# A change to a kernel

A Trainium2 kernel in raw Bass for eight cores. Each change is traced through the code before it is run; then its result is given, and at the end why.

## The inputs

The reference program's inputs, by name, type and shape, before any split over the cores:

~~~text
L0_attn_x: float32 [4, 4096, 1024]
L0_attn_w_down_q: float32 [512, 1024]
L0_attn_w_down_kv: float32 [512, 1024]
L0_attn_w_up_q: float32 [1024, 512]
L0_attn_w_up_k: float32 [1024, 512]
L0_attn_w_up_v: float32 [1024, 512]
L0_attn_w_out: float32 [1024, 1024]
L0_attn_ln_scale: float32 [1024]
L0_attn_ln_bias: float32 [1024]
L0_ffn_attention_mask: float32 [4, 1, 4096, 4096]
L0_ffn_position_ids: int32 [4, 4096]
L0_ffn_router_w: float32 [1024, 1]
L0_ffn_router_b: float32 [1]
L0_ffn_wq: float32 [1024, 1024]
L0_ffn_wk: float32 [1024, 1024]
L0_ffn_wv: float32 [1024, 1024]
L0_ffn_wo: float32 [1024, 1024]
L0_ffn_w1: float32 [1024, 4096]
L0_ffn_w2: float32 [4096, 1024]
L0_ffn_ln1: float32 [1024]
L0_ffn_ln2: float32 [1024]
~~~

## The kernel

This version passes the check below. Parts that the changes do not touch are left out, as marked.

~~~python
import numpy as np
import ml_dtypes
import concourse.bass as bass
import concourse.mybir as mybir
from concourse.bass_core_rust import IndirectOffsetOnAxis
F32 = mybir.dt.float32
BF16 = mybir.dt.bfloat16
I32 = mybir.dt.int32
AF = mybir.ActivationFunctionType
ALU = mybir.AluOpType
AXX = mybir.AxisListType.X
C0G = 0.7978845608028654
C1G = C0G * 0.044715
PI = 3.141592653589793
TWO_PI = 2.0 * PI
S, SQ, D, C, F = 4096, 2048, 1024, 512, 4096
NP = 8
NT = S // 128
NQT = SQ // 128
NBLK = S // 512
NQB = SQ // 512
DC, CC = D // 128, C // 128
KSEL, KC = 512, 511
NKC = S // 128
NU = NP * NQB
NS = NU * NKC
HEAD = NBLK - 2
RING = 8
QUADS = NKC // 4
PROJ_PACE = 5
BIG = float(2 * S)
SHUF = [i ^ 1 for i in range(32)]
def host_constants(perm):
# ... lines 34 to 46 left out
    return {
# ... lines 48 to 59 left out
        "c_iota": np.tile(np.arange(KSEL, dtype=np.float32), (128, 1)),
    }
CONST_SPECS = [
# ... lines 63 to 68 left out
    def __init__(self):
        self.n = {}
        self.k = 0
        self.last = None
    def up(self, sem):
        self.n[sem.name] = self.n.get(sem.name, 0) + 1
        self.k += 1
        self.last = (sem, self.n[sem.name])
        return sem, 1
class Side:
    def __init__(self, head, ffn, proj, outp):
        self.head = head
        self.ffn, self.proj, self.outp = ffn, proj, outp
        self.pair, self.due, self.done = 0, [], -1
        self.left = {p: proj(p) for p in range(1, NP)}
        self.open = set(range(1, NP))
        self.ffn_open, self.spare = True, 0
        self.now, self.turns = 0, 0
        self.steps = self.run()
    def may(self):
        return self.turns * PROJ_PACE <= self.now % (NQB * NKC)
    def fill(self):
        if self.spare:
            self.spare -= 1
            return
        yield from self.units()
        p, n = self.pair + 1, 0
        if p in self.open and self.may():
            self.turns += 1
            for end in self.left[p]:
                n += 1
                yield
                if end:
                    break
            else:
                self.open.discard(p)
        if n:
            self.spare = n - 1
        else:
            yield
    def units(self):
        while self.due:
            u = self.due.pop(0)
            if u == NU - NQB:
                for _ in self.ffn:
                    yield
                self.ffn_open = False
            if u >= NU - NQB:
                yield from self.outp(u - (NU - NQB))
            self.done = u
    def run(self):
        for _ in self.head:
            yield
        while True:
            yield from self.units()
            ran = False
            for end in self.ffn:
                ran = True
                if end is None:
                    yield from self.fill()
                    continue
                yield
                if end:
                    break
            else:
                self.ffn_open = False
            for _ in range(1):
                yield from self.units()
                p = self.pair + 1
                if p in self.open and self.may():
                    self.turns += 1
                    for end in self.left[p]:
                        ran = True
                        yield
                        if end:
                            break
                    else:
                        self.open.discard(p)
            if not ran:
                yield
    def step(self, i):
        self.now = i
        u, kc = divmod(i, NKC)
        if kc == (20 if u == NU - NQB + 1 else 12) and u > 0:
            self.due.append(u - 1)
        next(self.steps)
        if i % (NQB * NKC) == NQB * NKC - 1:
            while self.pair + 1 in self.open:
                next(self.steps)
            self.pair += 1
            self.turns = 0
    def finish(self):
        self.due.append(NU - 1)
        while self.done < NU - 1:
            next(self.steps)
GATHER_STEPS = 16
MASK_STEPS = 24
POS_STEPS = 4
FINAL_STEPS = 29
BASE_AT = (15, 26)
BASE_OUT = (22, 31)
QUOT_AT = (5, 6, 8, 9, 11, 12)
X1_STEPS = 14
RMS_STEPS = 12
BASES = 2 * NQT
THR = 32
ROUNDS = 7
ROUND_STEPS = 8
NCONST = 4
NLATE = 8
SEMS = (
    "a_bh a_bt a_c a_ex a_fex a_fl a_h a_ht a_own a_r a_r1 a_rm a_sin a_th a_un a_zt dA0 dA1 dA2 dA3 dBS dBX "
    "dC dL1 dL2 dMA0 dMA1 dMK dMT0 dMT1 dMT2 dO0 dO1 dOT0 dOT1 dPB dPC dPS dPW dRB dRW dSG0 dSG1 dST dSTW dTB dUA "
    "dUB dUK0 dUK1 dW10 dW11 dW12 dW13 dW20 dW21 dWD dWQ dCL dWO dWS0 dWS1 dX0 dX1 dX2 dX3 dX4 "
    "dX5 dXB dXS0 dXS1 dY0 dY1 dY2 dY3 dZS dZX0 dZX1 dZX2 dZX3 g_nb g_own g_vt p_al p_av p_c p_oh p_sc p_tp p_turn "
    "p_vb v_b v_b2 v_bs v_dig v_fo v_fr v_g v_gw v_hn v_idx v_mt v_mv v_nh v_oh v_ot v_own v_pr "
    "v_rm v_rope v_sc v_st v_tab v_tk v_turn v_u v_vb v_w v_wa v_y v_z ").split()
def build_program():
    nc = bass.Bass("TRN2", target_bir_lowering=False, dynamic_dma_scratch_size=8192)
    def ein(name, shape, dt=F32):
        return nc.dram_tensor(name, shape, dt, kind="ExternalInput").ap()
    def eout(name, shape, dt=F32):
        return nc.dram_tensor(name, shape, dt, kind="ExternalOutput").ap()
    x_in = ein("x", [S, D])
    m_in = ein("m", [4 * S, S // 4])
    pos_in = ein("pos", [128, NT], I32)
    wdq_t = ein("wdq_t", [D, C]); wdkv_t = ein("wdkv_t", [D, C])
    wuq_t = ein("wuq_t", [C, D]); wuk_t = ein("wuk_t", [C, D]); wuv_t = ein("wuv_t", [C, D])
    wo_t = ein("wo_t", [D, D])
    g2_in = ein("g2", [128, DC]); b2_in = ein("b2", [128, DC])
    rw_in = ein("rw", [D]); rb_in = ein("rb", [1])
    fwq = ein("fwq", [D, D]); fwk = ein("fwk", [D, D]); fwv = ein("fwv", [D, D]); fwo = ein("fwo", [D, D])
    fw1 = ein("fw1", [D, F]); fw2 = ein("fw2", [F, D])
    ln1_in = ein("ln1", [D]); ln2_in = ein("ln2", [D])
    cst = {nm: ein(nm, sh, dt) for nm, sh, dt in CONST_SPECS}
    y_out = eout("y", [SQ, D])
    o_scr = eout("o_scr", [NP, 128, SQ], BF16)
    sg_scr = eout("sg_scr", [SQ, D])
    a_scr = eout("a_scr", [SQ, D])
    st_scr = eout("st_scr", [S, 8])
    pos_scr = eout("pos_scr", [KSEL])
    mt_scr = eout("mt_scr", [S, KSEL])
    wuq_b = eout("wuq_b", [C, D], BF16); wuk_b = eout("wuk_b", [C, D], BF16); wuv_b = eout("wuv_b", [C, D], BF16)
    wo_b = eout("wo_b", [D, D], BF16)
    def sb(name, shape, dt):
        return nc.alloc_sbuf_tensor(name, shape, dt).ap()
    ckv = sb("ckv", [128, CC, S], BF16)
    cq = sb("cq", [128, CC, SQ], BF16)
    ctab = sb("ctab", [128, S], BF16)
    stab = sb("stab", [128, S], BF16)
    kt = sb("kt", [128, 2, S], BF16)
    vt = sb("vt", [128, 2, NKC, 192], BF16)
    qt = sb("qt", [128, 2, SQ], BF16)
    pt = sb("pt", [128, RING, 1024], BF16)
    r_q = sb("r_q", [128, 512], BF16)
    r_s = sb("r_s", [128, 512], BF16)
    osa = sb("osa", [128, 512], F32)
    osb = sb("osb", [128, 512], F32)
    den = sb("den", [128, 512], F32)
    dinv = sb("dinv", [128, 16], F32)
    dswp = sb("dswp", [128, 16], F32)
    bx = sb("bx", [128, 512], F32)
    bs = sb("bs", [128, 512], F32)
    rln, r12, nmr, w_pm = (den[:, NT * k:NT * k + NT] for k in range(4))
    bn = den[:, 128:152].rearrange("p (a c) -> p a c", a=2)
    tok, pos = osb[:, 0:NT].bitcast(I32), osb[:, NT:2 * NT].bitcast(I32)
    bxo = bx.bitcast(BF16)[:, 0:512]
    ots = sb("ots", [128, 512], BF16)
    wk = sb("wk", [128, 2, CC, 128], BF16)
    wq = sb("wq", [128, 2, CC, 128], BF16)
    wv = sb("wv", [128, 2, CC, 128], BF16)
    idbf = sb("idbf", [128, 128], BF16)
    upper = sb("upper", [128, 128], BF16)
    ones = sb("ones", [128, 128], BF16)
    kpad = sb("kpad", [128, 64], BF16)
    before = sb("before", [32, 32], BF16)
    small = sb("small", [128, 7], F32)
    g2c = sb("g2c", [128, DC], F32)
    b2c = sb("b2c", [128, DC], F32)
    b2bf = sb("b2bf", [128, DC], BF16)
    vb = sb("vb", [128, 2 * CC], F32)
    rbc = sb("rbc", [128, 1], F32)
    mv = sb("mv", [128, NT, 2], F32)
    w_all = sb("w_all", [128, NT], F32)
    r1 = sb("r1", [128, NT], F32)
    r13 = sb("r13", [128, NT], F32)
    r1h = sb("r1h", [128, NT], F32)
    nmh = sb("nmh", [128, NT], F32)
    tk = sb("tk", [128, 16], F32)
    tokhl = sb("tokhl", [128, 2 * NT + 1], BF16)
    self_ = sb("self_", [128, 8], F32)
    padc = sb("padc", [128, 1], F32)
    selc = sb("selc", [128, 8], I32)
    selh = sb("selh", [128, 16], I32)
    stc = sb("stc", [128, 4, 8], F32)
    rm = sb("rm", [128, 4, 3], F32)
    FKB = 66
    FA = sb("FA", [128, FKB * 512], BF16)
    def fb(kb, n):
        return FA[:, int(kb * 512):int(kb * 512) + n]
    def ff(kb, n):
        return FA[:, int(kb * 512):int(kb * 512) + 2 * n].bitcast(F32)
    def fi(kb, n):
        return FA[:, int(kb * 512):int(kb * 512) + 2 * n].bitcast(I32)
    xb = [ff(kb, D) for kb in (0, 4, 8, 12, 56, 60)]
    hb_ = [fb(16 + 2 * j, D) for j in range(2)]
    ht = [fb(20 + 8 * j, DC * 512).rearrange("p (c t) -> p c t", c=DC) for j in range(2)]
# ... lines 276 to 330 left out
    PS = nc.alloc_psum_tensor("PS", [128, 2048], F32).ap()
    PA = nc.alloc_psum_tensor("PA", [128, 512], F32).ap()
    PB = nc.alloc_psum_tensor("PB", [128, 512], F32).ap()
    PG = nc.alloc_psum_tensor("PG", [128, 1024], F32).ap()
# ... lines 335 to 337 left out
    def s_bank(i):
        return PS[:, (i % 2) * 1024:(i % 2) * 1024 + 1024]
    def o_buf(u):
        return bxo if u > NU - NQB and u % 2 else ots
    def unit(u):
        return u // NQB, u % NQB
    sem = {n: nc.alloc_semaphore(n) for n in SEMS}
    TURN, ROPE, AT = {}, {}, {}
    def c_turns(b):
        return 0 if b < 0 else 4 * (b + 1) + 4 * min(b + 1, NQB)
    def downs(b, j):
        if b == 0:
            return ([(0, 0), (0, 1), (0, 2), (0, 3)], [], [(1, 0), (1, 1)], [(1, 2), (1, 3)])[j]
        return [(0, j), (1, j)] if b < NQB else [(0, j)]
    def tensor_prog(e):
        t = Count()
        ropes = [0]
        def bank(key=None):
            k = t.k
            if k >= 2:
                e.wait_ge(sem["v_turn"], k - 1)
            if key is not None:
                TURN[key] = k + 1
            return gb[k % 2]
        def rope_key(key):
            ropes[0] += 1
            ROPE[key] = ropes[0]
        def k_turn(p, tb):
            b = bank()
            rope_key(("k", p, tb))
            for cc in range(CC):
                m = e.matmul(b, wk[:, p % 2, cc, :], ckv[:, cc, tb * 512:(tb + 1) * 512], start=(cc == 0), stop=(cc == CC - 1))
                if cc == 1:
                    yield False
            m.then_inc(*t.up(sem["p_turn"]))
            yield True
        def q_turn(p, tb):
            b = bank()
            rope_key(("q", p, tb))
            for cc in range(CC):
                m = e.matmul(b, wq[:, p % 2, cc, :], cq[:, cc, tb * 512:(tb + 1) * 512], start=(cc == 0), stop=(cc == CC - 1))
                if cc == 1:
                    yield False
            m.then_inc(*t.up(sem["p_turn"]))
            yield True
        def v_turn(p, n):
            b = bank(("v", p, n))
            for h in range(4):
                tile = 4 * n + h
                for cc in range(CC):
                    m = e.matmul(b[:, h * 128:(h + 1) * 128], ckv[:, cc, tile * 128:(tile + 1) * 128], wv[:, p % 2, cc, :],
                                 start=(cc == 0), stop=(cc == CC - 1))
                if h == 1:
                    yield False
            m.then_inc(*t.up(sem["p_turn"]))
            yield True
        def proj(p):
            if p == 1:
                e.wait_ge(sem["dUB"], 48)
            else:
                e.wait_ge(sem[f"dUK{p % 2}"], 48 * (p // 2))
            for tb in range(NBLK):
                yield from k_turn(p, tb)
            for tb in range(NQB):
                yield from q_turn(p, tb)
            for n in range(NBLK):
                yield from v_turn(p, n)
        def outp(qb):
            e.wait_ge(sem["dWO"], 16)
            e.wait_ge(sem[f"dOT{qb % 2}"], 16 * (qb // 2 + 1))
            e.wait_ge(sem["v_ot"], NU - NQB + qb + 1)
            for c in range(4):
                for hb in range(2):
# ... lines 411 to 418 left out
        def ffn():
# ... lines 420 to 523 left out
            for fp in range(NP):
# ... lines 525 to 540 left out
                for kc in range(4):
                    e.wait_ge(sem["a_fex"], 4 * fp + kc + 1)
                    for h in range(2):
                        m = e.matmul(b[64 * h:64 * h + 64, :], fv[:, kc, fp * 128 + 64 * h:fp * 128 + 64 * h + 64], fp_[:, kc, h * 512:(h + 1) * 512],
# ... lines 545 to 548 left out
                yield True
                b = bank(("den", fp))
                for kc in range(4):
                    for h in range(2):
# ... lines 553 to 617 left out
        def head():
            for b2 in range(HEAD, NBLK):
                yield from k_turn(0, b2)
                yield from v_turn(0, b2)
        def transposes(it):
            e.wait_ge(sem["a_h"], it + 1)
            if it >= 2:
                e.wait_ge(sem["a_ht"], it - 1)
            if it == 0:
                e.wait_ge(sem["dC"], 16 * NCONST)
            for dc in range(DC):
                m = e.transpose(tpb[it % 2][:, dc * 128:(dc + 1) * 128], hb_[it % 2][:, dc * 128:(dc + 1) * 128], idbf)
            m.then_inc(sem["p_tp"], 1)
        def bias_products(row):
            e.wait_ge(sem["a_un"], row + 1)
            e.wait_ge(sem["v_b2"], 1)
            for cs in range(CC):
                for dc in range(DC):
                    m = e.matmul(gb[1][:, 4 * row + cs:4 * row + cs + 1], (ukv, uq)[row][:, dc, cs * 128:(cs + 1) * 128], b2bf[:, dc:dc + 1],
                                 start=(dc == 0), stop=(dc == DC - 1))
            m.then_inc(sem["p_vb"], 1)
        nc_ = 0
        for it in range(NT + 4):
# ... lines 641 to 646 left out
            if 0 <= b1 < NBLK:
                e.wait_ge(sem["a_ht"], 4 * (b1 + 1))
                for row, o in downs(b1, j):
                    if nc_ in (0, 4):
                        e.wait_ge(sem["v_gw"], 1 + nc_ // 4)
                    if nc_ >= 4:
                        e.wait_ge(sem["a_c"], nc_ - 3)
                    for dc in range(DC):
                        m = e.matmul(cb[nc_ % 4], (wdkv, wdq)[row][:, dc, o * 128:(o + 1) * 128], ht[b1 % 2][:, dc, :], start=(dc == 0), stop=(dc == DC - 1))
# ... lines 656 to 662 left out
            if 0 <= b2 < HEAD:
                e.wait_ge(sem["a_c"], c_turns(b2))
                if b2 + j == 0:
                    e.wait_ge(sem["dUA"], 48)
# ... lines 667 to 676 left out
        side = Side(head(), ffn(), proj, outp)
        e.wait_ge(sem["a_ht"], NT)
        e.wait_ge(sem["a_c"], c_turns(NBLK - 1))
        e.wait_ge(sem["g_vt"], 1)
        e.wait_ge(sem["dCL"], 16 * NLATE)
# ... lines 682 to 702 left out
    def tensor_scores(e, i):
# ... lines 704 to 709 left out
        if i >= 2:
            e.wait_ge(sem["a_ex"], i - 1)
        sb_ = s_bank(i)
        for h in range(2):
# ... lines 714 to 716 left out
    def tensor_av(e, q, cross):
# ... lines 718 to 721 left out
        else:
            e.wait_ge(sem["a_ex"], 4 * q + 4)
            if q:
                e.wait_ge(sem["p_av"], q)
            if kc == 0 and u > 0:
                e.wait_ge(sem["a_fl"], u)
            if qb == 0:
                e.wait_ge(sem["v_turn"], TURN[("v", p, kc // 4)])
# ... lines 730 to 736 left out
    def vector_prog(e):
# ... lines 738 to 742 left out
        def turn():
            e.wait_ge(sem["p_turn"], t.k + 1)
            return gb[t.k % 2]
        def own():
            e.wait_ge(*c.last)
        def rope(cos, sin, dst):
            b = turn()
            if not ropes[0]:
                e.wait_ge(sem["dTB"], 32)
            if ropes[0]:
                e.wait_ge(sem["v_rope"], ropes[0])
            if frope[0]:
                e.wait_ge(sem["v_fr"], frope[0])
            e.tensor_copy(r_q, b).then_inc(*t.up(sem["v_turn"]))
            e.wait_ge(sem["v_turn"], t.k)
            e.stream_shuffle(r_s.bitcast(I32), r_q.bitcast(I32), SHUF).then_inc(*c.up(sem["v_own"]))
            e.tensor_tensor(dst, r_q, cos, ALU.mult).then_inc(*c.up(sem["v_own"]))
            own()
            e.tensor_tensor(r_s, r_s, sin, ALU.mult).then_inc(*c.up(sem["v_own"]))
            own()
            e.tensor_tensor(dst, dst, r_s, ALU.add).then_inc(sem["v_rope"], 1)
            ropes[0] += 1
        def ffn_rope(dst, fp):
            b = turn()
            e.wait_ge(sem["v_rope"], ropes[0])
            if frope[0]:
                e.wait_ge(sem["v_fr"], frope[0])
            if fp >= 2:
                e.wait_ge(sem["v_fo"], fp - 1)
            e.tensor_copy(r_q, b).then_inc(*t.up(sem["v_turn"]))
            e.wait_ge(sem["v_turn"], t.k)
            e.stream_shuffle(r_s.bitcast(I32), r_q.bitcast(I32), SHUF).then_inc(*c.up(sem["v_own"]))
            e.tensor_tensor(fot, r_q, fcos, ALU.mult).then_inc(*c.up(sem["v_own"]))
            own()
            e.tensor_tensor(rtmp, r_s, fsin, ALU.mult).then_inc(*c.up(sem["v_own"]))
            own()
            e.tensor_tensor(dst, fot, rtmp, ALU.add).then_inc(sem["v_fr"], 1)
            frope[0] += 1
        def k_turn(p, tb):
            yield False
            rope(ctab[:, tb * 512:(tb + 1) * 512], stab[:, tb * 512:(tb + 1) * 512], kt[:, p % 2, tb * 512:(tb + 1) * 512])
            yield True
        def q_turn(p, tb):
            yield False
            rope(ctab[:, tb * 512:(tb + 1) * 512], stab[:, tb * 512:(tb + 1) * 512], qt[:, p % 2, tb * 512:(tb + 1) * 512])
            yield True
        def v_turn(p, n):
            yield False
            b = turn().rearrange("p (t a d) -> p t a d", t=4, a=2)
            if n == 0 and p >= 2:
                e.wait_ge(sem["p_av"], QUADS * NQB * (p - 1))
            to = vt[:, p % 2, 4 * n:4 * n + 4, :].rearrange("p t (a d) -> p t a d", a=3)
            e.tensor_copy(to[:, :, 0:3:2, :], b).then_inc(*t.up(sem["v_turn"]))
            yield True
        def proj(p):
            for tb in range(NBLK):
                yield from k_turn(p, tb)
            for tb in range(NQB):
                yield from q_turn(p, tb)
            for n in range(NBLK):
                yield from v_turn(p, n)
        def head():
            for b2 in range(HEAD, NBLK):
                yield from k_turn(0, b2)
                yield from v_turn(0, b2)
        def quotient(u, k):
            if k == 0:
                e.wait_ge(sem["a_fl"], u + 1)
                e.wait_ge(sem["v_b"], min(BASES, 2 * u + 2))
                e.transpose(den[64:128, :], osa[64:128, :]).then_inc(*c.up(sem["v_own"]))
            elif k == 1:
                e.transpose(den[0:64, :], osb[0:64, :]).then_inc(*c.up(sem["v_own"]))
            elif k == 2:
                own()
                e.reciprocal(dinv[64:128, :], den[64:128, 0:512:32]).then_inc(*c.up(sem["v_own"]))
                e.reciprocal(dinv[0:64, :], den[0:64, 0:512:32]).then_inc(*c.up(sem["v_own"]))
                own()
                e.tensor_copy(dswp[0:64, :], dinv[64:128, :]).then_inc(*c.up(sem["v_own"]))
                e.tensor_copy(dswp[64:128, :], dinv[0:64, :]).then_inc(*c.up(sem["v_own"]))
            elif k == 3:
                own()
                e.transpose(den.rearrange("p (b j) -> p b j", j=32), dswp.unsqueeze(2).broadcast_to([128, 16, 32])).then_inc(*c.up(sem["v_own"]))
            elif k == 4:
                if 1 <= u <= NU - NQB:
                    e.wait_ge(sem[f"dO{(u - 1) % 2}"], 16 * ((u - 1) // 2 + 1))
                if u == NU - NQB + 1:
                    e.wait_ge(sem["dBS"], 32 * BASES)
                if u >= NU - NQB + 2:
                    e.wait_ge(sem["p_turn"], TURN[("op", u - (NU - NQB) - 2, 3, 1)])
                own()
                e.tensor_tensor(o_buf(u)[0:64, :], osa[0:64, :], den[0:64, :], ALU.mult).then_inc(*c.up(sem["v_own"]))
            elif k == 5:
                e.tensor_tensor(o_buf(u)[64:128, :], osb[64:128, :], den[64:128, :], ALU.mult).then_inc(sem["v_ot"], 1)
        def base(j, k):
            if k == 0:
                e.wait_ge(sem["a_bh"], j + 1)
                e.wait_ge(sem["a_bt"], j + 1)
                e.scalar_tensor_tensor(bs, bs, 1.0, den, ALU.add, ALU.mult).then_inc(sem["v_bs"], 1)
            elif k == 1:
                e.wait_ge(sem["v_bs"], 2 * j + 1)
                e.tensor_tensor(den, den, bs, ALU.mult).then_inc(sem["v_bs"], 1)
            elif k == 2:
                e.wait_ge(sem["v_bs"], 2 * j + 2)
                e.scalar_tensor_tensor(bx, den, 2.0, bx, ALU.mult, ALU.add).then_inc(sem["v_b"], 1)
        def outp(qb):
            for cc in range(4):
                n = qb * 4 + cc
                sg, a = sgt[n % 2], at[n % 4]
                for hb in range(2):
                    yield
                    yield
                    h = slice(hb * 512, hb * 512 + 512)
                    b = turn()
                    if hb == 0:
                        e.wait_ge(sem[f"dSG{n % 2}"], 16 * (n // 2 + 1))
                        e.wait_ge(sem[f"dA{n % 4}"], 16 * (n // 4 + 1))
                    e.tensor_tensor(sg[:, h], b, sg[:, h], ALU.mult).then_inc(*t.up(sem["v_turn"]))
                    e.wait_ge(sem["v_turn"], t.k)
                    e.tensor_tensor(a[:, h], sg[:, h], a[:, h], ALU.add).then_inc(sem["v_y"], 1)
                    yield
        def ffn():
            lo, hi, st, thr, cnt, tmp, pas, nd = (tk[:, k:k + 1] for k in range(8))
            e.wait_ge(sem["v_wa"], 1)
            e.wait_ge(sem["p_c"], c_turns(NBLK - 1))
            e.wait_ge(sem["dCL"], 16 * NLATE)
            e.tensor_copy(tokf, tok).then_inc(*c.up(sem["v_own"]))
            e.tensor_reduce(tmp, w_all, AXX, ALU.max, apply_absolute_value=True).then_inc(*c.up(sem["v_own"]))
            own()
            e.tensor_scalar(diag, idbf, tmp, None, ALU.mult).then_inc(sem["v_tk"], 1)
            yield None
            b = turn()
            e.tensor_reduce(tmp, b[:, 0:128], AXX, ALU.max).then_inc(*t.up(sem["v_turn"]))
            e.wait_ge(sem["v_turn"], t.k)
            e.tensor_scalar(hi, tmp, 1.01, 1e-30, ALU.mult, ALU.add).then_inc(*c.up(sem["v_own"]))
            own()
            e.tensor_scalar(lo, hi, -1.0, None, ALU.mult).then_inc(*c.up(sem["v_own"]))
            yield True
            for r in range(ROUNDS):
                own()
                e.tensor_tensor(st, hi, lo, ALU.subtract).then_inc(*c.up(sem["v_own"]))
                own()
                e.tensor_scalar(st, st, 1.0 / (THR + 1), None, ALU.mult).then_inc(*c.up(sem["v_own"]))
                own()
                e.tensor_scalar(thrs, iota[:, 1:THR + 1], st, lo, ALU.mult, ALU.add).then_inc(*c.up(sem["v_own"]))
                own()
                e.tensor_tensor(pas32, w_all.unsqueeze(1).broadcast_to([128, THR, NT]),
                                thrs.unsqueeze(2).broadcast_to([128, THR, NT]), ALU.is_ge).then_inc(*c.up(sem["v_own"]))
                yield None
                yield None
                own()
                e.tensor_reduce(flags, pas32, AXX, ALU.add).then_inc(*c.up(sem["v_own"]))
                own()
                e.tensor_copy(cntb, flags).then_inc(sem["v_tk"], 1)
                for _ in range(ROUND_STEPS - 2):
                    yield None
                b = turn()
                e.tensor_scalar(flags, b[:, 0:THR], float(KSEL), 0.0, ALU.is_ge, ALU.add, accum_out=pas).then_inc(*t.up(sem["v_turn"]))
                e.wait_ge(sem["v_turn"], t.k)
                e.tensor_scalar(tmp, pas, 1.0, None, ALU.add).then_inc(*c.up(sem["v_own"]))
                e.tensor_scalar(thr, pas, THR - 0.5, 1.0e30, ALU.is_ge, ALU.mult).then_inc(*c.up(sem["v_own"]))
                own()
                e.tensor_scalar(tmp, tmp, st, lo, ALU.mult, ALU.add).then_inc(*c.up(sem["v_own"]))
                own()
                e.tensor_tensor(tmp, tmp, thr, ALU.max).then_inc(*c.up(sem["v_own"]))
                own()
                e.tensor_tensor(hi, hi, tmp, ALU.min).then_inc(*c.up(sem["v_own"]))
                e.tensor_scalar(lo, pas, st, lo, ALU.mult, ALU.add).then_inc(*c.up(sem["v_own"]))
                yield True
            own()
            e.tensor_scalar(mhi, w_all, hi, None, ALU.is_ge).then_inc(*c.up(sem["v_own"]))
            e.tensor_scalar(mtmp, w_all, lo, None, ALU.is_ge).then_inc(*c.up(sem["v_own"]))
            own()
            e.tensor_tensor(mtie, mtmp, mhi, ALU.subtract).then_inc(sem["v_tk"], 1)
            for _ in range(3):
                yield None
            b = turn()
            e.tensor_copy(crep, b[0:32, 0:128]).then_inc(*c.up(sem["v_own"]))
            e.tensor_reduce(tmp, b[:, 256:288], AXX, ALU.add).then_inc(*t.up(sem["v_turn"]))
            e.wait_ge(sem["v_turn"], t.k)
            own()
            e.tensor_scalar(nd, tmp, -1.0, float(KC), ALU.mult, ALU.add).then_inc(sem["v_tk"], 1)
            yield True
            for _ in range(2):
                yield None
            b = turn()
            e.wait_ge(sem["v_tk"], ROUNDS + 3)
            e.tensor_scalar(mtmp, b[:, 0:32], nd, None, ALU.is_le).then_inc(*t.up(sem["v_turn"]))
            e.wait_ge(sem["v_turn"], t.k)
            e.tensor_tensor(mtmp, mtmp, mtie, ALU.mult).then_inc(*c.up(sem["v_own"]))
            own()
            e.tensor_tensor(msel, mtmp, mhi, ALU.add).then_inc(sem["v_tk"], 1)
# ... lines 934 to 948 left out
            e.tensor_tensor(rank, rank, msel, ALU.mult).then_inc(*c.up(sem["v_own"]))
            own()
            e.scalar_tensor_tensor(ridx, rank, float(KSEL), tokf, ALU.add, ALU.add).then_inc(*c.up(sem["v_own"]))
            yield True
            own()
            def onehot(it):
                if it >= 4:
                    e.wait_ge(sem["p_oh"], it - 3)
                e.tensor_scalar(oh[it % 4], iota, ridx[:, it:it + 1], None, ALU.is_equal).then_inc(sem["v_oh"], 1)
# ... lines 958 to 968 left out
                              b[0:2, :].rearrange("d (g k i) -> d g k i", g=4, k=4)[:, :, k, :]).then_inc(*c.up(sem["v_own"]))
# ... lines 970 to 980 left out
            e.tensor_scalar(self_[:, 3:8:4], self_[:, 3:8:4], padc, None, ALU.add).then_inc(*c.up(sem["v_own"]))
# ... lines 982 to 993 left out
                e.scalar_tensor_tensor(x, x, stc[:, k, 1:2], ln1b, ALU.subtract, ALU.mult).then_inc(*c.up(sem["v_own"]))
# ... lines 995 to 1008 left out
            e.tensor_scalar(th, th, invb, None, ALU.mult).then_inc(*c.up(sem["v_own"]))
            for j, shift in ((0, 0.0), (1, PI / 2.0)):
                if j:
                    e.wait_ge(sem["a_sin"], 1)
                own()
                e.tensor_scalar(tw, th, 1.0 / TWO_PI, 0.5 + shift / TWO_PI, ALU.mult, ALU.add).then_inc(*c.up(sem["v_own"]))
                own()
                e.tensor_copy(tz, tw).then_inc(*c.up(sem["v_own"]))
                own()
                e.tensor_copy(tw, tz).then_inc(*c.up(sem["v_own"]))
                own()
                e.scalar_tensor_tensor(tw, tw, -TWO_PI, th, ALU.mult, ALU.add).then_inc(*c.up(sem["v_own"]))
                own()
                e.tensor_scalar(tw, tw, shift, None, ALU.add).then_inc(*c.up(sem["v_own"]))
                yield None
                own()
                e.tensor_scalar(tzf, tw, PI, TWO_PI, ALU.is_gt, ALU.mult).then_inc(*c.up(sem["v_own"]))
                own()
                e.tensor_tensor(tw, tw, tzf, ALU.subtract).then_inc(*c.up(sem["v_own"]))
                own()
                e.tensor_scalar(tzf, tw, -PI, TWO_PI, ALU.is_lt, ALU.mult).then_inc(*c.up(sem["v_own"]))
# ... lines 1030 to 1035 left out
            for n in range(16):
# ... lines 1037 to 1041 left out
                if n == 3:
                    e.wait_ge(sem["a_sin"], 2)
                    e.tensor_scalar(fsin, fsin, sgnb, None, ALU.mult).then_inc(sem["v_tab"], 1)
                mask_rows()
# ... lines 1046 to 1050 left out
            def qk(fp):
                for j in range(2):
                    yield False
                    yield False
                    if fp + j == 0:
                        e.wait_ge(sem["v_tab"], 1)
                        e.wait_ge(sem["dMT0"], 64 * 3)
                        e.wait_ge(sem["dMT1"], 64 * 3)
                        e.wait_ge(sem["dMT2"], 64 * 2)
                    ffn_rope((fq if j == 0 else fk)[fp % 2], fp)
                    AT["f"] = side.now
                    yield True
            yield from qk(0)
            for fp in range(NP):
                for kc in range(4):
                    n = 4 * fp + kc
                    for h in range(2):
# ... lines 1068 to 1070 left out
                        if n >= 2:
                            e.wait_ge(sem["a_fex"], n - 1)
                        if kc + h == 0 and fp:
                            e.wait_ge(sem["v_fo"], fp)
# ... lines 1075 to 1090 left out
                b = turn()
                e.wait_ge(sem["a_fex"], 4 * fp + 4)
                e.reciprocal(ms[1][:, 0:512], b).then_inc(*t.up(sem["v_turn"]))
                e.wait_ge(sem["v_turn"], t.k)
# ... lines 1095 to 1101 left out
                    e.tensor_scalar(x1[:, kk, :], x1[:, kk, :], stc[:, kk, 1:2], stc[:, kk, 2:3], ALU.subtract, ALU.mult).then_inc(*c.up(sem["v_own"]))
# ... lines 1103 to 1115 left out
                e.scalar_tensor_tensor(hn, x1[:, k, :], 1.0, x1[:, k, :], ALU.mult, ALU.mult, accum_out=rm[:, k, 0:1]).then_inc(*c.up(sem["v_own"]))
# ... lines 1117 to 1121 left out
            for k in range(4):
                if k == 0:
                    e.wait_ge(sem["a_rm"], 1)
                    e.wait_ge(sem["dL2"], 16)
                if k:
# ... lines 1127 to 1135 left out
            def gelu_end(k):
                e.wait_ge(sem["a_th"], k + 1)
                e.scalar_tensor_tensor(h1g[:, k % 8, :], gu[k % 2], 1.0, gh[k % 2], ALU.add, ALU.mult).then_inc(sem["v_g"], 1)
            for g in range(4):
# ... lines 1140 to 1152 left out
                    e.tensor_tensor(gu[k % 2], gh[k % 2], gh[k % 2], ALU.mult).then_inc(*c.up(sem["v_own"]))
# ... lines 1154 to 1176 left out
                    e.tensor_scalar(x1[:, k, :], x1[:, k, :], stc[:, k, 0:1], None, ALU.mult).then_inc(*c.up(sem["v_own"]))
# ... lines 1178 to 1183 left out
                e.tensor_scalar(zt, zx[k], stc[:, k, 1:2], stc[:, k, 2:3], ALU.subtract, ALU.mult).then_inc(*c.up(sem["v_own"]))
# ... lines 1185 to 1191 left out
            for k in range(4):
                e.wait_ge(sem["a_zt"], k + 1)
                e.scalar_tensor_tensor(zs[k], zs[k], 1.0, x1[:, k, :], ALU.add, ALU.mult).then_inc(*c.up(sem["v_own"]))
                own()
                e.tensor_scalar(zt, zx[k], stc[:, k, 1:2], stc[:, k, 2:3], ALU.subtract, ALU.mult).then_inc(*c.up(sem["v_own"]))
                yield None
                e.tensor_scalar(zs[k], zs[k], 0.5, None, ALU.mult).then_inc(*c.up(sem["v_own"]))
                own()
                e.tensor_tensor(zt, zt, zs[k], ALU.mult).then_inc(*c.up(sem["v_own"]))
# ... lines 1201 to 1221 left out
        for it in range(NT + 4):
# ... lines 1223 to 1236 left out
                e.bn_stats(bn[:, it % 2, 0:6], x[:, 0:512]).then_inc(*c.up(sem["v_own"]))
                e.bn_stats(bn[:, it % 2, 6:12], x[:, 512:1024]).then_inc(*c.up(sem["v_own"]))
# ... lines 1239 to 1246 left out
            if it == NT:
                e.wait_ge(sem["a_r1"], 2)
                e.wait_ge(sem["dRB"], 16)
                e.wait_ge(sem["v_w"], NT)
                e.tensor_tensor(w_all, w_pm, r1, ALU.mult).then_inc(*c.up(sem["v_own"]))
                e.tensor_scalar(r1h, r1, 0.5, None, ALU.mult).then_inc(*c.up(sem["v_own"]))
                own()
                e.tensor_scalar(w_all, w_all, rbc, None, ALU.add).then_inc(sem["v_wa"], 1)
                e.scalar_tensor_tensor(nmh, mv[:, :, 0], -1.0, r1h, ALU.mult, ALU.mult).then_inc(sem["v_nh"], 1)
                e.wait_ge(sem["v_wa"], 1)
                e.wait_ge(sem["a_h"], NT)
                e.wait_ge(sem["dCL"], 16 * NLATE)
                e.tensor_copy(statt[:, :, 5], pos).then_inc(*c.up(sem["v_own"]))
                e.memset(statt[:, :, 6:8], 0.0).then_inc(*c.up(sem["v_own"]))
                e.tensor_copy(statt[:, :, 0], w_all).then_inc(*c.up(sem["v_own"]))
                e.tensor_copy(statt[:, :, 1], mv[:, :, 0]).then_inc(*c.up(sem["v_own"]))
                e.tensor_copy(statt[:, :, 2], r1).then_inc(*c.up(sem["v_own"]))
                e.tensor_copy(statt[:, :, 3], r13).then_inc(*c.up(sem["v_own"]))
# ... lines 1265 to 1291 left out
    def scalar_prog(e):
        c = Count()
        def proj(p):
            for _ in range(2 * NBLK + NQB):
                yield False
                yield True
        def head():
            for _ in range(2 * (NBLK - HEAD)):
                yield False
                yield True
        def outp(qb):
            for _ in range(24):
                yield
        def copies(u):
            e.wait_ge(sem["p_av"], QUADS * (u + 1))
            if u >= 1:
                e.wait_ge(sem["v_ot"], u)
            e.activation(osa, PA, AF.Copy).then_inc(*c.up(sem["a_own"]))
            e.activation(osb, PB, AF.Copy).then_inc(sem["a_fl"], 1)
        def rest(n):
            for _ in range(n - 1):
                yield False
            yield True
        def ffn():
# ... lines 1316 to 1333 left out
            for j, to in ((0, fsin), (1, fcos)):
                yield None
                e.wait_ge(sem["v_sc"], j + 1)
                e.activation(to, tw, AF.Sin).then_inc(sem["a_sin"], 1)
                yield None
                yield None
# ... lines 1340 to 1345 left out
            for fp in range(NP):
                for kc in range(4):
# ... lines 1348 to 1351 left out
                    if fp:
                        e.wait_ge(sem["p_turn"], TURN[("den", fp - 1)])
                    e.activation(fp_[:, kc, :], ms[n % 2], AF.Exp).then_inc(sem["a_fex"], 1)
                    yield None
                if fp + 1 < NP:
# ... lines 1357 to 1367 left out
            for n in range(RMS_STEPS):
                if n == 6:
                    e.wait_ge(sem["v_rm"], 1)
                    e.activation(rm[:, :, 2], rm[:, :, 1], AF.Ln).then_inc(*c.up(sem["a_own"]))
                    e.wait_ge(*c.last)
                    e.activation(rm[:, :, 2], rm[:, :, 2], AF.Exp, scale=-0.5).then_inc(sem["a_rm"], 1)
                yield None
            for _ in range(4):
# ... lines 1376 to 1379 left out
            for g in range(4):
                for f in range(8):
                    k = 8 * g + f
                    yield False
                    yield False
                    e.wait_ge(sem["v_u"], k + 1)
                    e.activation(gu[k % 2], gu[k % 2], AF.Tanh, scale=C1G).then_inc(sem["a_th"], 1)
                    yield True
                for _ in range(2):
                    yield None
                for _ in range(8):
                    yield from rest(3)
            for _ in range(6):
                yield None
            for k in range(4):
                yield None
                e.wait_ge(sem["v_pr"], k + 1)
                e.activation(zs[k], x1[:, k, :], AF.Tanh, scale=0.5).then_inc(sem["a_zt"], 1)
                yield None
            for _ in range(15):
                yield None
        e.dma_start(out=rwb, in_=rw_in.partition_broadcast(128)).then_inc(sem["dRW"], 16)
        for dst, src in ((small, cst["c_small"]), (idbf, cst["c_idbf"]), (g2c, g2_in), (b2c, b2_in)):
            e.dma_start(out=dst, in_=src).then_inc(sem["dC"], 16)
        e.dma_start(out=rbc, in_=rb_in.partition_broadcast(128)).then_inc(sem["dRB"], 16)
        e.wait_ge(sem["dC"], 16 * NCONST)
        def rstd(it):
            e.wait_ge(sem["v_mv"], it + 1)
            e.activation(rln[:, it:it + 1], mv[:, it, 1:2], AF.Ln, bias=e10, scale=1.0 + 1e-5).then_inc(*c.up(sem["a_own"]))
            e.wait_ge(*c.last)
            e.activation(r12[:, it:it + 1], rln[:, it:it + 1], AF.Exp, scale=-0.5).then_inc(sem["a_r"], 1)
        def normed(k):
            e.wait_ge(sem["g_nb"], k + 1)
            if k >= 2:
                e.wait_ge(sem["p_tp"], k - 1)
            e.activation(hb_[k % 2], xb[k % 6], AF.Identity, bias=nmr[:, k:k + 1], scale=r12[:, k:k + 1]).then_inc(sem["a_h"], 1)
        def turned(k):
            tb, jj = divmod(k, 4)
            e.wait_ge(sem["p_tp"], k + 1)
            if jj == 0 and tb >= 2:
                e.wait_ge(sem["p_c"], c_turns(tb - 2))
            e.activation(ht[tb % 2][:, :, jj * 128:(jj + 1) * 128], tpb[k % 2].rearrange("p (c t) -> p c t", c=DC), AF.Copy).then_inc(sem["a_ht"], 1)
        down_at = {6 + 4 * b + j: downs(b, j) for b in range(NBLK) for j in range(4)}
        down_at[6], down_at[7] = downs(0, 0)[0:2], downs(0, 0)[2:4]
        nc_ = 0
        for it in range(NT + 6):
            if it <= 3:
                rstd(it)
            if 1 <= it <= NT:
                normed(it - 1)
            if 1 <= it <= 4:
                turned(it - 1)
            if 4 <= it < NT:
                rstd(it)
            if 6 <= it <= NT + 1:
                turned(it - 2)
            b1 = (it - 6) // 4
            if it == 7:
                for dst, src in ((ctab, cst["c_ctab"]), (stab, cst["c_stab"])):
                    e.dma_start(out=dst, in_=src).then_inc(sem["dTB"], 16)
            for row, o in down_at.get(it, ()):
                if nc_ in (0, 4):
                    e.wait_ge(sem["v_vb"], 1 + nc_ // 4)
                e.wait_ge(sem["p_c"], nc_ + 1)
                e.activation((ckv, cq)[row][:, o, b1 * 512:(b1 + 1) * 512], cb[nc_ % 4], AF.Identity,
                             bias=vb[:, CC * row + o:CC * row + o + 1]).then_inc(sem["a_c"], 1)
                nc_ += 1
            if it in (4, 7):
                e.wait_ge(sem["dWD" if it == 4 else "dWQ"], 16)
                st, w = ((skv, ukv), (sq, uq))[it // 5]
                e.activation(w, st, AF.Copy).then_inc(sem["a_un"], 1)
            if it == NT:
                e.wait_ge(sem["v_mv"], NT)
                e.wait_ge(sem["a_r"], NT)
                e.activation(rln, mv[:, :, 1], AF.Ln, bias=e5).then_inc(*c.up(sem["a_own"]))
                e.wait_ge(*c.last)
                e.activation(r1, rln, AF.Exp, scale=-0.5).then_inc(sem["a_r1"], 1)
                e.wait_ge(sem["a_r1"], 1)
                e.activation(rln, mv[:, :, 1], AF.Ln, bias=e11, scale=1.0 + 1e-6).then_inc(*c.up(sem["a_own"]))
                e.wait_ge(*c.last)
                e.activation(r13, rln, AF.Exp, scale=-0.5).then_inc(sem["a_r1"], 1)
        side = Side(head(), ffn(), proj, outp)
        e.wait_ge(sem["v_w"], NT)
        for i in range(NS):
            u, kc = divmod(i, NKC)
            p, qb = unit(u)
            e.wait_ge(sem["p_sc"], i + 1)
            if i >= RING:
                e.wait_ge(sem["p_av"], (i - RING) // 4 + 1)
            e.activation(pt[:, i % RING, :], s_bank(i), AF.Exp, scale=0.125).then_inc(sem["a_ex"], 1)
            if u and kc == 3:
                copies(u - 1)
            if kc in BASE_AT and 2 * u < BASES:
                j = 2 * u + BASE_AT.index(kc)
                n = j // 2
                e.wait_ge(sem["v_nh"], 1)
                e.wait_ge(sem["dBX"], 16 * (j + 1))
                if u:
                    e.wait_ge(sem["v_ot"], u)
                if j:
                    e.wait_ge(sem["v_b"], j)
                e.activation(den, bx, AF.Identity, bias=nmh[:, n:n + 1], scale=r1h[:, n:n + 1]).then_inc(sem["a_bh"], 1)
                e.activation(bs, bx, AF.Tanh, bias=nmh[:, n:n + 1], scale=r1h[:, n:n + 1]).then_inc(sem["a_bt"], 1)
            if kc == 20 and 0 < u <= NU - NQB:
                e.wait_ge(sem["v_ot"], u)
                pp, qq = unit(u - 1)
                e.dma_start(out=o_scr[pp, :, qq * 512:(qq + 1) * 512], in_=ots).then_inc(sem[f"dO{(u - 1) % 2}"], 16)
            if kc == 16 and qb == 1 and p + 2 < NP:
                e.wait_ge(sem["v_rope"], ROPE[("q", p, NQB - 1)])
                e.wait_ge(sem["dPC"], 16 * 3)
                e.wait_ge(sem["p_turn"], TURN[("v", p, NBLK - 1)])
                for dst, src in ((wk, wuk_b), (wq, wuq_b), (wv, wuv_b)):
                    e.dma_start(out=dst[:, p % 2], in_=src[:, (p + 2) * 128:(p + 3) * 128].rearrange("(cc p) o -> p cc o", p=128)).then_inc(sem[f"dUK{p % 2}"], 16)
            if i >= 3:
                side.step(i - 3)
        copies(NU - 1)
        for i in range(NS - 3, NS):
            side.step(i)
        side.finish()
    def sync_prog(e):
        for it in range(NT):
            if it >= 6:
                e.wait_ge(sem["v_w"], it - 5)
                e.wait_ge(sem["a_h"], it - 5)
            e.dma_start(out=xb[it % 6], in_=x_in[it * 128:(it + 1) * 128, :]).then_inc(sem[f"dX{it % 6}"], 16)
            if it in (3, 5):
                st, w = ((skv, wdkv_t), (sq, wdq_t))[it // 4]
                e.dma_start(out=st, in_=w.rearrange("(c p) o -> p c o", p=128)).then_inc(sem["dWQ" if it == 5 else "dWD"], 16)
            if it == 12:
                for dst, src in ((upper, cst["c_upper"]), (ones, cst["c_ones"]), (kpad, cst["c_kpad"]), (before, cst["c_before"]),
                                 (tok, cst["c_tok"]), (pos, pos_in), (tokhl, cst["c_tokhl"]), (iota, cst["c_iota"])):
                    e.dma_start(out=dst, in_=src).then_inc(sem["dCL"], 16)
        sync_base_in(e, 0)
        e.wait_ge(sem["p_c"], c_turns(NBLK - 1))
        e.dma_start(out=ln1b, in_=ln1_in.partition_broadcast(128)).then_inc(sem["dL1"], 16)
        for i in range(NS):
            u, kc = divmod(i, NKC)
            for j, k0 in ((2 * u, BASE_OUT[0]), (2 * u + 1, BASE_OUT[1])):
                if kc == k0 and 0 <= j < BASES:
                    sync_base_out(e, j)
                    if j + 1 < BASES:
                        e.wait_ge(sem["dBS"], 32 * (j + 1))
                        sync_base_in(e, j + 1)
            if i == AT["st"]:
                e.wait_ge(sem["v_st"], 1)
                e.dma_start(out=st_scr.rearrange("(t p) c -> p t c", p=128), in_=statt).then_inc(sem["dSTW"], 16)
            for part in range(8):
                if i == AT[("mt", part)]:
                    e.wait_ge(sem["v_mt"], 2 * (4 * (part // 2) + 3) + part % 2 + 1)
                    for g in range(4):
                        e.dma_start(out=mt_scr[part * 512:(part + 1) * 512, 128 * g:128 * g + 128].rearrange("(b i) q -> i b q", i=32),
                                    in_=m2[part % 3][32 * g:32 * g + 32].rearrange("i b k j -> i b (k j)")).then_inc(sem[f"dMT{part % 3}"], 16)
            if i == AT["hn"]:
                e.wait_ge(sem["dST"], 16 * 4)
                e.dma_start(out=pos_scr.rearrange("(k p) -> p k", p=128), in_=stc[:, :, 5], allow_slow_non_contiguous=True).then_inc(sem["dPS"], 16)
            if i == AT["hn"] + 8:
                e.wait_ge(sem["dPS"], 16)
                e.wait_ge(sem["dSTW"], 16)
                e.dma_start(out=th, in_=pos_scr.partition_broadcast(128)).then_inc(sem["dPB"], 16)
            if i == AT["f"]:
                e.wait_ge(sem["v_fr"], 2 * NP)
                e.dma_start(out=ln2b, in_=ln2_in.partition_broadcast(128)).then_inc(sem["dL2"], 16)
        e.wait_ge(sem["dZS"], 16 * 8)
        e.wait_ge(sem["dO0"], 16 * (NU - NQB) // 2)
        e.wait_ge(sem["dO1"], 16 * (NU - NQB) // 2)
        e.wait_ge(sem["dPW"], 16)
        e.dma_start(out=wo, in_=wo_b.rearrange("(c p) o -> p c o", p=128)).then_inc(sem["dWO"], 16)
        for qb in range(2):
            e.dma_start(out=ot[qb], in_=o_scr[0:7, :, qb * 512:(qb + 1) * 512].rearrange("c p t -> p c t")).then_inc(sem[f"dOT{qb}"], 16)
        for n in range(NQT):
            if n >= 2:
                e.wait_ge(sem["v_y"], 2 * (n - 1))
            e.dma_start(out=sgt[n % 2], in_=sg_scr[n * 128:(n + 1) * 128, :]).then_inc(sem[f"dSG{n % 2}"], 16)
            if n >= 4:
                e.wait_ge(sem[f"dY{n % 4}"], 16 * (n // 4))
            e.dma_start(out=at[n % 4], in_=a_scr[n * 128:(n + 1) * 128, :]).then_inc(sem[f"dA{n % 4}"], 16)
            if n >= 2:
                e.dma_start(out=y_out[(n - 2) * 128:(n - 1) * 128, :], in_=at[(n - 2) % 4]).then_inc(sem[f"dY{(n - 2) % 4}"], 16)
            if n in (6, 10):
                qb = (n + 2) // 4
                e.wait_ge(sem["p_turn"], TURN[("op", qb - 2, 3, 1)])
                e.dma_start(out=ot[qb % 2], in_=o_scr[0:7, :, qb * 512:(qb + 1) * 512].rearrange("c p t -> p c t")).then_inc(sem[f"dOT{qb % 2}"], 16)
        for n in (NQT - 2, NQT - 1):
            e.wait_ge(sem["v_y"], 2 * (n + 1))
            e.dma_start(out=y_out[n * 128:(n + 1) * 128, :], in_=at[n % 4]).then_inc(sem[f"dY{n % 4}"], 16)
        for k in range(4):
            e.wait_ge(sem[f"dY{k}"], 16 * 4)
    def sync_base_in(e, j):
        n, h = divmod(j, 2)
        e.dma_start(out=bx, in_=x_in[n * 128:(n + 1) * 128, h * 512:(h + 1) * 512]).then_inc(sem["dBX"], 16)
    def sync_base_out(e, j):
        n, h = divmod(j, 2)
        e.wait_ge(sem["v_b"], j + 1)
        e.dma_start(out=sg_scr[n * 128:(n + 1) * 128, h * 512:(h + 1) * 512], in_=bs).then_inc(sem["dBS"], 16)
        e.dma_start(out=a_scr[n * 128:(n + 1) * 128, h * 512:(h + 1) * 512], in_=bx).then_inc(sem["dBS"], 16)
    def gpsimd_prog(e):
        c = Count()
        def own():
            e.wait_ge(*c.last)
        def gather(out, src, k, done, top=S):
            e.indirect_dma_start(out, None, src, IndirectOffsetOnAxis(selc[:, k:k + 1], 0), bounds_check=top - 1, oob_is_err=False).then_inc(sem[done], 16)
        e.memset(vt[:, :, :, 64:128], 1.0).then_inc(sem["g_vt"], 1)
        for it in range(NT):
            e.wait_ge(sem["a_r"], it + 1)
            e.tensor_scalar(nmr[:, it:it + 1], mv[:, it, 0:1], r12[:, it:it + 1], -1.0, ALU.mult, ALU.mult).then_inc(sem["g_nb"], 1)
            if it not in (6, 16):
# ... lines 1586 to 1639 left out
        for k in range(4):
            gather(x1[:, k, :], x_in, k, "dXB")
        e.wait_ge(sem["p_turn"], TURN[("den", NP - 1)])
        for k in range(4):
            load_w1(e, k)
# ... lines 1645 to 1659 left out
        for k in range(4):
            gather(zx[k], x_in, k, f"dZX{k}")
        e.wait_ge(sem["dBS"], 32 * BASES)
        for k in range(4):
            e.wait_ge(sem["v_z"], k + 1)
# ... lines 1665 to 1667 left out
    def load_w(e, dst, src, qn):
        e.dma_start(out=dst.rearrange("p (c o) -> p c o", c=DC), in_=src[:, qn * 256:(qn + 1) * 256].rearrange("(c p) o -> p c o", p=128)).then_inc(sem[f"dWS{qn % 2}"], 16)
    def load_qk(e, fp):
        for j, src in ((0, fwq), (1, fwk)):
            e.dma_start(out=wsl[fp % 2][:, j * 1024:(j + 1) * 1024].rearrange("p (c o) -> p c o", c=DC),
                        in_=src[:, fp * 128:(fp + 1) * 128].rearrange("(c p) o -> p c o", p=128)).then_inc(sem[f"dWS{fp % 2}"], 16)
    def load_w1(e, k):
        e.dma_start(out=w1s[k % 4], in_=fw1[:, k * 128:(k + 1) * 128].rearrange("(c p) f -> p c f", p=128)).then_inc(sem[f"dW1{k % 4}"], 16)
    def load_w2(e, g, hb):
        e.dma_start(out=w2s[hb], in_=fw2[g * 1024:(g + 1) * 1024, hb * 512:(hb + 1) * 512].rearrange("(c p) o -> p c o", p=128)).then_inc(sem[f"dW2{hb}"], 16)
    def gather_mask(e, c, n):
        h, k = divmod(n, 4)
        if n >= 2:
            e.wait_ge(sem["v_mt"], 2 * (n - 1))
        if k == 3:
            e.memset(m1[n % 2], 0.0).then_inc(*c.up(sem["g_own"]))
            e.wait_ge(*c.last)
        e.indirect_dma_start(m1[n % 2], None, m_in, IndirectOffsetOnAxis(selh[:, n:n + 1], 0),
                             bounds_check=4 * S - 1, oob_is_err=False).then_inc(sem[f"dMA{n % 2}"], 16)
# ... lines 1687 to 1701 left out
    for core in range(2 * x.shape[0]):
# ... lines 1703 to 1727 left out
def kernel(**inputs):
    from concourse.bass_utils import run_bass_kernel_spmd
    nc = build_program()
    in_maps = make_in_maps(inputs)
    res = run_bass_kernel_spmd(nc, in_maps, core_ids=list(range(len(in_maps))))
    out = np.zeros((inputs["L0_attn_x"].shape[0], S, D), np.float32)
    for core, r in enumerate(res.results):
        b, half = core // 2, core % 2
        out[b, half * SQ:(half + 1) * SQ] = r["y"]
    return out
~~~

## The check

Each version is built for the chip and then run in the instruction-level simulator with its race detector on. The run must end, and the outputs must be finite and agree with the reference within bounds. A version can fail by a data race, a semaphore race, a deadlock, NaN or inf, wrong values, a read of memory that it has not written, or a refusal by the build. The simulator fills memory that was never written with NaN and refuses most reads of bytes that still belong to an earlier tile.

## Change 1, to the kernel above

~~~diff
--- before.py
+++ after.py
@@ -177,7 +177,7 @@
 NCONST = 4
 NLATE = 8
 SEMS = (
-    "a_bh a_bt a_c a_ex a_fex a_fl a_h a_ht a_own a_r a_r1 a_rm a_sin a_th a_un a_zt dA0 dA1 dA2 dA3 dBS dBX "
+    "a_bt a_c a_ex a_fex a_fl a_h a_ht a_own a_r a_r1 a_rm a_sin a_th a_un a_zt dA0 dA1 dA2 dA3 dBS dBX "
     "dC dL1 dL2 dMA0 dMA1 dMK dMT0 dMT1 dMT2 dO0 dO1 dOT0 dOT1 dPB dPC dPS dPW dRB dRW dSG0 dSG1 dST dSTW dTB dUA "
     "dUB dUK0 dUK1 dW10 dW11 dW12 dW13 dW20 dW21 dWD dWQ dCL dWO dWS0 dWS1 dX0 dX1 dX2 dX3 dX4 "
     "dX5 dXB dXS0 dXS1 dY0 dY1 dY2 dY3 dZS dZX0 dZX1 dZX2 dZX3 g_nb g_own g_vt p_al p_av p_c p_oh p_sc p_tp p_turn "
@@ -835,7 +835,14 @@
                 e.tensor_tensor(o_buf(u)[64:128, :], osb[64:128, :], den[64:128, :], ALU.mult).then_inc(sem["v_ot"], 1)
         def base(j, k):
             if k == 0:
-                e.wait_ge(sem["a_bh"], j + 1)
+                n = j // 2
+                e.wait_ge(sem["dBX"], 16 * (j + 1))
+                if n:
+                    e.wait_ge(sem["v_ot"], n)
+                if j:
+                    e.wait_ge(sem["v_b"], j)
+                e.tensor_scalar(den, bx, r1h[:, n:n + 1], nmh[:, n:n + 1], ALU.mult, ALU.add).then_inc(*c.up(sem["v_own"]))
+                own()
                 e.wait_ge(sem["a_bt"], j + 1)
                 e.scalar_tensor_tensor(bs, bs, 1.0, den, ALU.add, ALU.mult).then_inc(sem["v_bs"], 1)
             elif k == 1:
@@ -1474,11 +1481,9 @@
                 n = j // 2
                 e.wait_ge(sem["v_nh"], 1)
                 e.wait_ge(sem["dBX"], 16 * (j + 1))
-                if u:
-                    e.wait_ge(sem["v_ot"], u)
                 if j:
                     e.wait_ge(sem["v_b"], j)
-                e.activation(den, bx, AF.Identity, bias=nmh[:, n:n + 1], scale=r1h[:, n:n + 1]).then_inc(sem["a_bh"], 1)
+                    e.wait_ge(sem["dBS"], 32 * j)
                 e.activation(bs, bx, AF.Tanh, bias=nmh[:, n:n + 1], scale=r1h[:, n:n + 1]).then_inc(sem["a_bt"], 1)
             if kc == 20 and 0 < u <= NU - NQB:
                 e.wait_ge(sem["v_ot"], u)
~~~

### Trace

1. The hunks, in order.
 - Hunk 1 removes "a_bh" from SEMS; "a_bt" stays.
 - Hunk 2, in vector_prog's `base(j, 0)`: drops the wait on a_bh. It adds waits on dBX, v_ot (if n) and v_b (if j), a `tensor_scalar` that writes den [128, 512] F32 from bx, r1h[:, n] and nmh[:, n], an increment of v_own and an `own()`.
 - Hunk 3, in scalar_prog: drops the wait on v_ot and the Identity activation into den; adds a wait `dBS >= 32*j` before the Tanh into bs.

2. Hunk 1: does any line still name a_bh? Among the printed lines its only incrementer was the removed activation and its only waiter the removed line in `base`. `sem = {n: nc.alloc_semaphore(n) for n in SEMS}` would fail for a leftover use only at lookup, and no printed line has one. Lines 1265 to 1291, which call `base`, are left out; that end of vector_prog is not guessed at.

3. Same arithmetic? The old activation gave `scale*in + bias` = r1h*bx + nmh. The new one is `bx mult r1h, add nmh`, in that operand order. The index n = j//2 equals u on the scalar side, since j = 2u + 0 or 1: j=0 gives column 0, j=17 column 8, j=31 column 15. r1h and nmh have NT = 32 columns. The values agree up to rounding.

4. Legality: two [128,1] pointer scalars, both F32. The Trainium skill's Vector page asks that two such scalars in one instruction share a dtype, and they do. Everything starts at partition 0 in SBUF, so the page's condition on quadrants for two SBUF inputs is not met: there is only one tensor input. `n` is local to `base`, and r1h and nmh are names of build_program.

5. Is nmh ready for vector's first read? It is written at it == NT by vector with `then_inc(sem["v_nh"], 1)`, and the new block has no v_nh wait. For j = 0 the waits before the new read are only dBX >= 16; a_bt comes after it. So v_nh orders nothing here by itself.

6. Follow the vector queue after nmh. It runs the statt copies with increments of v_own, then the head side work: `rope` does `e.wait_ge(sem["v_turn"], t.k)` and then `own()`, all on instructions issued after nmh. The queue is strict FIFO by the skill's PSUM page. Does a later completion stand for an earlier one? The kernel needs that elsewhere: `copies` increments a_fl only on osb, yet quotient reads osa after a_fl; the upper half of o_buf increments v_ot while the DMA of all of ots waits on v_ot alone. So a waited-for completion later than nmh covers it, and many vector instructions lie between, so the skill's back-to-back stale read does not arise. r1h is stronger: its v_own increment is followed directly by `own()`. Closed, on the condition that `base(0, 0)` comes after some such side step. The scalar part is at kc 15; the call on vector is in the left-out lines.

7. First write of den, j = 0. den holds rln, r12, nmr, w_pm in columns 0 to 127 and bn in 128 to 151. The old writer was scalar; the new one is vector. Who still reads those columns?
 - r12 and nmr: scalar's `normed`, ending in a_h; vector waits `a_h >= NT` at it == NT. gpsimd's read of r12 precedes g_nb, on which `normed` waits, so a_h covers it.
 - rln: scalar's last read makes r13 and the second a_r1; vector waits `a_r1 >= 2`.
 - w_pm: vector's own read into w_all, whose v_own increment `own()` covers.
 - bn: read on vector for mv; scalar waits `v_mv >= NT` before a_r1, so that read precedes too.
 All are before the new write.

8. Later writes of den. For j = 1: n = 0, so no v_ot; `v_b >= 1` follows base(0,2), the last reader of den. For j = 2: n = 1, `v_ot >= 1` follows quotient(0, 5), the last reader in that quotient, and `v_b >= 2`. For j = 31: n = 15, v_ot >= 15, v_b >= 31. In the other direction, quotient(u, 0) waits `v_b >= min(32, 2u+2)` before its transpose into den, so quotient 15 waits for 32, that is base 31. No overlap.

9. Can vector wait on itself for ever? v_ot and v_b are both incremented by vector. Previously vector waited for a_bh j+1, and scalar gave that only after v_ot >= u and v_b >= j. Vector's queue therefore already had quotient(u-1, 5) and base(j-1, 2) ahead of base(j, 0), or the passing version would have hung. The new waits demand the same values at the same place, as does dBX 16*(j+1). No new cycle.

10. RAW inside the block: `tensor_scalar(den...)` raises v_own through `c.up`, and `own()` waits for exactly that count. Then a_bt >= j+1 guards bs, and the in-place `scalar_tensor_tensor` reads both. The v_bs counts, two per j, do not move. `own` uses c.last at build time, so 32 more increments shift all later counts consistently.

11. bx. The new vector read and scalar's Tanh both read it, which is harmless. The next writer is base(j, 2), behind v_bs and so behind a_bt and the tensor_scalar. The next DMA into bx waits on dBS 32*(j+1), after v_b. Before j = 0 the fill is `sync_base_in(e, 0)`, covered by dBX >= 16.

12. Hunk 3: the removed v_ot wait on scalar. What did it protect? den, which scalar no longer writes here. bs is not an operand of quotient; bxo aliases bx and serves only units above NU - NQB. `copies` keeps its own v_ot wait, and so does the DMA of ots at kc == 20. Nothing printed leaned on the removed one.

13. bs before the Tanh of j: base(j-1, 1) read it, covered by `v_b >= j`; sync's DMA out of bs is covered by `dBS >= 32*j`. dBX 16*(j+1) was already issued only after that dBS value, so the wait is implied and cannot deadlock. Could other increments meet it? At j = 1 the target 32 is the sum of both DMAs of out 0; out 1 needs v_b 2, which needs this Tanh. The full total is awaited, as the skill's DMA page requires. At j = 31 it is 992 of 1024.

14. Similarly for vector's dBX: load j+1 is issued only after out j, which needs base(j, 2); at the wait only loads 0 to j can have counted. No ambiguity.

15. Weighing: every moved access has a wait that closes it. The riskiest is vector's first read of nmh without v_nh, closed by the `v_turn` and `own()` waits of the head's `rope` on later instructions of the same FIFO queue. The next is den's first write, closed by `a_h >= NT`, `a_r1 >= 2` and, for w_pm, vector's `own()`. The remaining doubt is the unseen call site in lines 1265 to 1291. The forecast is that the version should pass.

Verdict before the run: it passes the check (chance of passing: 89 in 100).

### Result

The version passed the check. It also gave the right result on a Trainium2 chip.

## Why change 1 passed

A near version failed with a data race:

~~~text
RaceCondition: Single-core race (core 0)
WRITE(den) without proper synchronization with prior op READ(den) which is DVE instruction #412, but this WRITE is only synchronized with DVE instructions through #409.
Prior Instruction I-13347 : DVE TensorTensor out=[dt.bfloat16@ots_set+32768:[[512, 64], [1, 512]]] in=[dt.float32@osb_set+32768:[[512, 64], [1, 512]], dt.float32@den_set+32768:[[512, 64], [1, 512]]] op=AluOpType.mult  update:S[v_ot]++1
[cut]
~~~

From that version to this one:

~~~diff
--- before.py
+++ after.py
@@ -838,4 +838,8 @@
                 n = j // 2
                 e.wait_ge(sem["dBX"], 16 * (j + 1))
+                if n:
+                    e.wait_ge(sem["v_ot"], n)
+                if j:
+                    e.wait_ge(sem["v_b"], j)
                 e.tensor_scalar(den, bx, r1h[:, n:n + 1], nmh[:, n:n + 1], ALU.mult, ALU.add).then_inc(*c.up(sem["v_own"]))
                 own()
~~~

The easiest place to break was the new vector write of `den`, placed in `base(j, 0)` while `quotient` also uses `den` on the same engine. Its last reader there is `e.tensor_tensor(o_buf(u)[64:128, :], osb[64:128, :], den[64:128, :], ALU.mult)`, which raises `v_ot`. The line `e.wait_ge(sem["v_ot"], n)` holds the write until quotient n-1 has finished.

The near version lacked that line. Its message names this reader, I-13347 (`osb`, `den`, `update:S[v_ot]++1`), as DVE #412, while the write was ordered only through #409. The cut message does not print the writer, but the printed waits leave only the new `tensor_scalar`: the next quotient writes `den` after `a_fl`, which `copies` gives only after `v_ot`, and the write in `base(j, 1)` waits for a later vector increment of `v_bs`. Its remaining wait, `dBX`, does not cover the quotient: load j follows `v_b` and `dBS` of base j-1, and for even j quotient j/2 - 1 itself waits for that `v_b` before it starts, so the load may come before that quotient ends.

By the same chain, `dBX` already implies `v_b >= j`, so `v_ot` is the added wait that closes the named pair; a version with only that one was not run.

The deciding rule is the message's: queue order on DVE does not synchronise a write with an earlier read. The Vector page says likewise that DRAIN is no visibility fence, though it measures read-after-write. Formerly scalar's own `e.wait_ge(sem["v_ot"], u)` protected the write.

The trace in hindsight. Step 8 decided it: `v_ot >= 1` for j = 2 follows quotient(0, 5), the same line as the reader in the near version's message (which does not print the unit), and for j = 31 the wait is 15. Step 15 ranked the `nmh` read above the first write of `den` and did not rank the later writes; the near version's run shows an omission caught at one of those. Step 6 inferred that a waited-for later vector completion covers earlier ones; the message's "through #409" counts in the same way. Steps 2, 6 and 15 rested on the left-out call site of `base`, and step 7 on the left-out read of `bn`; the pass settles them for the simulator, and the chip gave the right result in its run.

To carry over. When a write of a shared buffer moves to the engine that also reads it, check that the waits for the last readers move with it, since queue order alone was reported as a race here. Check each reader separately: here `dBX` already covered the `base` reader but not the `quotient` reader.
